# A change to a kernel

A Trainium2 kernel in raw Bass. Each change is traced through the code before it is run; then its result is given, and at the end why.

## The inputs

From the reference program:

~~~python
kernel_name = 'mk_cond_seq_d2_seqx_r4_9a159a'
~~~

The reference program's inputs, by name, type and shape:

~~~text
x: float32 [64, 64, 256]
cond_1024: float32 [64, 256]
mask_BxS_bf0: bool [64, 64]
L0_cond_Wqkv: float32 [256, 768]
L0_cond_Wproj: float32 [256, 256]
L0_cond_bproj: float32 [256]
L0_cond_W1: float32 [256, 1024]
L0_cond_b1: float32 [1024]
L0_cond_W2: float32 [1024, 256]
L0_cond_b2: float32 [256]
L0_cond_g1: float32 [256]
L0_cond_be1: float32 [256]
L0_cond_g2: float32 [256]
L0_cond_be2: float32 [256]
L0_cond_Wada: float32 [256, 1536]
L0_cond_bada: float32 [1536]
L1_cond_w_adaln1: float32 [512, 256]
L1_cond_b_adaln1: float32 [512]
L1_cond_w_adaln2: float32 [512, 256]
L1_cond_b_adaln2: float32 [512]
L1_cond_wq: float32 [256, 256]
L1_cond_bq: float32 [256]
L1_cond_wk: float32 [256, 256]
L1_cond_bk: float32 [256]
L1_cond_wv: float32 [256, 256]
L1_cond_bv: float32 [256]
L1_cond_wo: float32 [256, 256]
L1_cond_bo: float32 [256]
L1_cond_w1: float32 [1024, 256]
L1_cond_b1: float32 [1024]
L1_cond_w2: float32 [256, 1024]
L1_cond_b2: float32 [256]
~~~

## The kernel

This version passes the check below. Parts that the changes do not touch are left out, as marked.

~~~python
from contextlib import ExitStack
import numpy as np
import concourse.bass as bass
from concourse import mybir
F32 = mybir.dt.float32
BF16 = mybir.dt.bfloat16
U8 = mybir.dt.uint8
ALU = mybir.AluOpType
ACT = mybir.ActivationFunctionType
AX = mybir.AxisListType
P = 128
NSEQ, S, D = 64, 64, 256
H, HD = 16, 16
MLP = 1024
BS = 8
NB = NSEQ // BS
BT = BS * S
NT = BT // P
KT = D // P
MC = MLP // P
PAIRS = P // (2 * HD)
PP = H // 4
VW = 4 * HD + 2
# ... lines 24 to 28 left out
COLS = {}
for _name, _n in (("g1", 2), ("be1", 2), ("g2", 2), ("be2", 2), ("bada_sc_a", 2), ("bada_sh_a", 2),
                  ("bada_sc_m", 2), ("bada_sh_m", 2), ("b1_0", 8), ("sc1_1", 2), ("sh1_1", 2),
                  ("sc2_1", 2), ("sh2_1", 2), ("bq", 2), ("bk", 2), ("bv", 2), ("b1_1", 8),
# ... lines 33 to 35 left out
ROWS = ("bproj_0", "bproj_1", "b2_0", "b2_1", "bada_gt_a", "bada_gt_m")
class Step:
    def __init__(self, attn, mlp, nxt, before_attn=None, before_mlp=None, late=False):
        self.attn, self.mlp, self.nxt = attn, mlp, nxt
        self.before_attn, self.before_mlp, self.late = before_attn, before_mlp, late
def even_step(i):
    return Step((2 * i - 1, 0, i), (2 * i - 2, 1, i - 2), (2 * i, 1, i - 1), (1, i - 2), (0, i - 1))
def odd_step(i, last=False):
    nxt = (2 * i + 1, 1, i) if last else (2 * i + 1, 0, i + 1)
    return Step((2 * i, 1, i - 1), (2 * i - 1, 0, i), nxt, (0, i), (1, i - 2), late=last)
def schedule(eng, step):
    step(Step((0, 0, 0), None, (1, 0, 1)))
    step(Step((1, 0, 1), (0, 0, 0), (2, 1, 0), (0, 0), None, late=True))
# ... lines 49 to 56 left out
def wait(eng, sem, value):
    if isinstance(value, int) and value <= 0:
        return
    eng.wait_ge(sem, value)
def build(nc, a, out):
    with ExitStack() as ctx:
        def sb(name, shape, dt=F32):
            return ctx.enter_context(nc.sbuf_tensor(name, shape, dt))
        def sem(name):
            return ctx.enter_context(nc.semaphore(name))
# ... lines 67 to 70 left out
        causal = sb("causal", [P, S], BF16)
        cols = sb("cols", [P, NCOLS])
        rows = sb("rows", [P, len(ROWS), D])
        wqkv = [sb(f"wqkv{l}", [P, KT, 3 * D]) for l in range(2)]
        wproj = [sb(f"wproj{l}", [P, KT, D]) for l in range(2)]
        w1 = [sb(f"w1_{l}", [P, KT, MLP]) for l in range(2)]
        w2 = [sb(f"w2_{l}", [P, MC, D]) for l in range(2)]
        mod_mul = sb("mod_mul", [P, 2, 2, KT, NSEQ])
        mod_add = sb("mod_add", [P, 2, 2, KT, NSEQ])
# ... lines 80 to 82 left out
        condT = sb("condT", [P, KT, NSEQ])
        siluT = sb("siluT", [P, KT, NSEQ])
        col1 = sb("col1", [P, 8])
        gates = sb("gates", [NSEQ, 2, D])
# ... lines 87 to 93 left out
        xmT_a = sb("xmT_a", [P, KT, BT])
        stats_a_buf = sb("stats_a", [P, NT, 6])
# ... lines 96 to 98 left out
        qexp = sb("qexp", [P, KT, BS, PAIRS, S])
        kpar = sb("kpar", [P, KT, 2, BT])
        vals = sb("vals", [P, BS, PP, VW])
        probs = sb("probs", [P, 4, H // 2 * S])
        probsT = sb("probsT", [P, 2, H // 2 * S])
        row_max = sb("row_max", [P, 2, H // 2])
        recip = sb("recip", [P, 2, PP, 2])
        attn_n = sb("attn_n", [P, 2, PP, 2, HD])
        attnT = sb("attnT", [P, KT, BT])
        gated_a = sb("gated_a", [P, 2, D])
        pad_u8 = sb("pad_u8", [P, BT], U8)
        pad_bf = sb("pad_bf", [P, BT], BF16)
        gate_m = sb("gate_m", [P, NT, D])
        res_m = sb("res_m", [P, NT, D])
        xn_m = sb("xn_m", [P, NT, D])
        xmT_m = sb("xmT_m", [P, KT, BT])
        stats_m = sb("stats_m", [P, NT, 6])
        mv_m = sb("mv_m", [P, NT, 2])
        ve_m = sb("ve_m", [P, NT])
        rstd_m = sb("rstd_m", [P, NT])
        hid = sb("hid", [P, MC, BT])
        gated_m = sb("gated_m", [P, 2, D])
        tmp_mod = sb("tmp_mod", [P, 2, BT])
        wada = hid[:, 0:6, :].rearrange("p a b -> p (a b)").rearrange("p (k n) -> p k n", k=KT)
        wad1 = xmT_m[:, :, :].rearrange("p k n -> p (k n)").rearrange("p (k n) -> p k n", k=KT)
        wad2 = attnT[:, :, :].rearrange("p k n -> p (k n)").rearrange("p (k n) -> p k n", k=KT)
        bank_s = [ctx.enter_context(nc.psum_tensor(f"bank_s{i}", [P, 512], F32)) for i in range(2)]
# ... lines 126 to 131 stand in the diff
        wqkv_loaded, wproj_loaded, w1_loaded, w2_loaded = sems("wqkv_loaded"), sems("wproj_loaded"), sems("w1_loaded"), sems("w2_loaded")
        zeroed, setup_dve, setup_exp = sem("zeroed"), sem("setup_dve"), sem("setup_exp")
        bk_ready, pool_const = sem("bk_ready"), sem("pool_const")
        silu_ready, mods_done, gates_done, fold_done = sem("silu_ready"), sem("mods_done"), sem("gates_done"), sem("fold_done")
        tables_ready, gates_ready = sem("tables_ready"), sem("gates_ready")
        x_loaded, gate_a_loaded, gate_m_loaded = sem("x_loaded"), sem("gate_a_loaded"), sem("gate_m_loaded")
        pad_loaded, pad_ready = sem("pad_loaded"), sem("pad_ready")
        stored = sem("stored")
        stats_done_a, var_done_a, rstd_done_a, xn_done_a = sem("stats_done_a"), sem("var_done_a"), sem("rstd_done_a"), sem("xn_done_a")
        aggr_done_a = sem("aggr_done_a")
        xnT_done_a, mod_mul_a, mod_add_a = sem("xnT_done_a"), sem("mod_mul_a"), sem("mod_add_a")
        qk_done, v_done = sem("qk_done"), sem("v_done")
        q_act, q_dve, k_act, k_dve = sem("q_by_act"), sem("q_by_dve"), sem("k_by_act"), sem("k_by_dve")
        v_act, v_dve = sem("v_by_act"), sem("v_by_dve")
        scores_done, max_done, shifted, probs_ready = sem("scores_done"), sem("max_done"), sem("shifted"), sem("probs_ready")
        probsT_done, probsT_ready, pv_done, recip_done = sem("probsT_done"), sem("probsT_ready"), sem("pv_done"), sem("recip_done")
        attn_n_ready, attn_nT_done, attnT_ready = sem("attn_n_ready"), sem("attn_nT_done"), sem("attnT_ready")
# ... lines 149 to 162 left out
        def col(name, k=0):
            at = COLS[name][0] + k
            return cols[:, at:at + 1]
        def row(name):
            return rows[:, ROWS.index(name), :]
        block = ctx.enter_context(nc.Block())
        @block.sync
        def _(sp):
            def load_x(b):
                sp.dma_start(x_in[0][:, :, :], x_v[b]).then_inc(x_loaded, 16)
            def load_gate(which, dst, b, loaded):
                for s in range(2):
                    src = gate_v[which, b, s]
                    sp.dma_start(dst[s * S:(s + 1) * S, :, :], src.unsqueeze(0).to_broadcast([S, NT, D])).then_inc(loaded, 8 * 2)
            def load_pad(at):
                sp.dma_start(pad_u8[:, :], a["pad"][bass.ds(at, BT)].unsqueeze(0).to_broadcast([P, BT])).then_inc(pad_loaded, 16)
# ... lines 179 to 182 left out
            sp.dma_start(wada, a["wada"].rearrange("(k p) n -> p k n", p=P)).then_inc(wada_loaded, 16)
            sp.dma_start(wqkv[0][:, :, :], a["wqkv0"].rearrange("(k p) n -> p k n", p=P)).then_inc(wqkv_loaded[0], 16)
            sp.dma_start(identb[:, :], a["identb"]).then_inc(const_loaded, 16)
            sp.dma_start(causal[:, :], a["causal"]).then_inc(const_loaded, 16)
            sp.dma_start(rows[:, :, :], a["rows"].unsqueeze(0).to_broadcast([P, len(ROWS), D])).then_inc(rows_loaded, 16)
            sp.dma_start(wad1, a["wad1"].rearrange("(k p) n -> p k n", p=P)).then_inc(wad1_loaded, 16)
            sp.dma_start(wad2, a["wad2"].rearrange("(k p) n -> p k n", p=P)).then_inc(wad1_loaded, 16)
            for l in range(2):
                if l:
                    sp.dma_start(wqkv[l][:, :, :], a[f"wqkv{l}"].rearrange("(k p) n -> p k n", p=P)).then_inc(wqkv_loaded[l], 16)
                sp.dma_start(wproj[l][:, :, :], a[f"wproj{l}"].rearrange("(k p) n -> p k n", p=P)).then_inc(wproj_loaded[l], 16)
                sp.dma_start(w1[l][:, :, :], a[f"w1_{l}"].rearrange("(k p) n -> p k n", p=P)).then_inc(w1_loaded[l], 16)
                sp.dma_start(w2[l][:, :, :], a[f"w2_{l}"].rearrange("(k p) n -> p k n", p=P)).then_inc(w2_loaded[l], 16)
            sp.wait_ge(gates_ready, 2)
            sp.dma_start(gate_dram.rearrange("g s d -> s g d"), gates[:, :, :]).then_inc(stored, 16)
# ... lines 198 to 200 left out
            def step(st):
                if st.attn:
                    _, l, b = st.attn
                    more = not (isinstance(b, int) and b == NB - 1)
                    if st.nxt and st.nxt[1] == 1:
                        wait(sp, pad_ready, st.nxt[2])
# ... lines 207 to 209 left out
                    if st.nxt and st.nxt[1] == 1:
                        load_pad(st.nxt[2] * BT)
                if st.mlp:
                    _, lm, bm = st.mlp
                    if lm == 1:
                        wait(sp, mlp_out[1], NT * (bm + 1))
                        sp.dma_start(out_v[bm], x_out[:, :, :]).then_inc(stored, 16)
# ... lines 217 to 219 left out
                if st.mlp and lm == 0 and not (isinstance(bm, int) and bm == NB - 1):
                    wait(sp, down_gated, NT * (bm + 1))
                    load_gate(1, gate_m, bm + 1, gate_m_loaded)
            schedule(sp, step)
            sp.wait_ge(stored, 16 * (NB + 1))
        @block.tensor
        def _(pe):
            seen = set()
            def first_use(sem_, value=16):
                if sem_.name not in seen:
                    seen.add(sem_.name)
                    pe.wait_ge(sem_, value)
            def norm_transposes(which, n, xn, xn_done, done, banks, free):
                wait(pe, xn_done, NT * (n + 1))
                for k in range(KT):
                    free(k)
# ... lines 236 to 242 stand in the diff
                norm_transposes("a", n, xn_a, xn_done_a, xnT_done_a, bank_s, free)
            def transposes_m(m):
                def free(k):
                    if m_before[0] is not None:
                        lp, bp = m_before[0]
                        wait(pe, down_read[lp], NT * bp + 3 + k)
                norm_transposes("m", m, xn_m, xn_done_m, xnT_done_m, bank_l, free)
            m_before = [None]
            def qkv(n, l):
                first_use(wqkv_loaded[l])
# ... lines 253 to 290 stand in the diff
                pe.matmul(bank[:, :].rearrange("p (g k) -> p g k", k=S), identb[:, :], mask.unsqueeze(1).to_broadcast([P, H // 2, S]), start=True, stop=False)
                for j in range(KT):
                    for u in range(2):
                        pp = 2 * j + u
                        mm = pe.matmul(bank[:, pp * P:(pp + 1) * P].rearrange("p (e k) -> p e k", e=2), qexp[:, j, s, 2 * u:2 * u + 2, :].rearrange("p a q -> p (a q)"),
                                       kpar[:, j, :, s * S:(s + 1) * S], start=False, stop=(pp == PP - 1))
# ... lines 297 to 310 stand in the diff
                    if s >= 2:
                        wait(pe, proj_read[l], NT * before[2] + s // 2)
                    elif before[0] is not None:
                        wait(pe, proj_read[before[0]], NT * (before[1] + 1))
                for pp in range(PP):
                    mm = pe.matmul(bank_o[s % 2][:, pp * VW:(pp + 1) * VW], probsT[:, s % 2, pp * P:(pp + 1) * P], vals[:, s, pp, :], start=True, stop=True)
                mm.then_inc(pv_done, 1)
            def attn_transpose(n, s):
                wait(pe, attn_n_ready, 16 * n + 2 * s + 2)
                pe.transpose(bank_o[s % 2][:, OT0:OT0 + P], attn_n[:, s % 2, :, :, :].rearrange("p a e d -> p (a e d)"), ident[:, :]).then_inc(attn_nT_done, 1)
            def project(n, l, t):
                first_use(wproj_loaded[l])
                wait(pe, attnT_ready, BS * n + 2 * t + 2)
                for k in range(KT):
                    mm = pe.matmul(bank_o[0][:, 0:D], attnT[:, k, t * P:(t + 1) * P], wproj[l][:, k, :], start=(k == 0), stop=(k == KT - 1))
                mm.then_inc(proj_done, 1)
            def up(m, l, c):
                first_use(w1_loaded[l])
                if c == 0:
                    wait(pe, mod_add_m, KT * (m + 1))
                    wait(pe, mod_mul_m, KT * (m + 1))
                if c >= 2:
                    wait(pe, gelu_done, MC * m + c - 1)
# ... lines 334 to 350 stand in the diff
            for which, at in enumerate((1, 0, 4, 3)):
                for j in range(KT):
                    for k in range(KT):
                        c0 = at * D + j * P
                        o0 = (which * KT + j) * NSEQ
                        mm = pe.matmul(bank_s[0][:, o0:o0 + NSEQ], wada[:, k, c0:c0 + P], siluT[:, k, :], start=(k == 0), stop=(k == KT - 1))
# ... lines 357 to 363 stand in the diff
                w = (wad1, wad2)[which // 2]
                for j in range(KT):
                    for k in range(KT):
                        c0 = (which % 2) * D + j * P
                        o0 = (which * KT + j) * NSEQ
                        mm = pe.matmul(bank_l[0][:, o0:o0 + NSEQ], w[:, k, c0:c0 + P], condT[:, k, :], start=(k == 0), stop=(k == KT - 1))
# ... lines 370 to 376 stand in the diff
                    n, l, b = st.attn
                    before = (*(st.before_attn or (None, None)), b)
                    qkv(n, l)
                if st.mlp:
                    m, lm, bm = st.mlp
                    if isinstance(m, int) and m == 0:
                        pe.wait_ge(tables_ready, 2)
                    transposes_m(m)
                if not st.attn:
                    for c in range(MC):
                        up(m, lm, c)
                    for t in range(NT):
                        down(m, lm, bm, t)
                    return
                for s in (0, 1):
                    scores(n, l, b, s)
                if isinstance(n, int) and n == 0:
                    first_use(wproj_loaded[1])
                    for k in range(KT):
                        mm = pe.matmul(bank_l[1][:, 0:D], bv_wide[:, k, :], wproj[1][:, k, :], start=(k == 0), stop=(k == KT - 1))
                    mm.then_inc(fold_done, 1)
                if st.mlp:
                    for c in range(MC // 2):
                        up(m, lm, c)
                for g in range(1, BS // 2):
                    for s in (2 * g, 2 * g + 1):
# ... lines 403 to 444 stand in the diff
            schedule(pe, step)
        @block.vector
        def _(dve):
            def stats(n, x, arrived, st_, mv, ve, done, aggr, var, read):
                for t in range(NT):
                    arrived(t)
                    dve.bn_stats(st_[:, t, :], x[:, t, :]).then_inc(done, 1)
                wait(dve, done, NT * (n + 1))
                wait(dve, read, NT * n)
                dve.memset(carrier[:, :], 0.0)
                for t in range(NT):
                    dve.bn_aggr(mv[:, t, :], st_[:, t, :]).then_inc(aggr, 1)
                wait(dve, aggr, NT * (n + 1))
                dve.tensor_scalar(ve[:, :], mv[:, :, 1], EPS, None, ALU.add).then_inc(var, 1)
            def normalise(n, x, mv, rstd, xn, rstd_done, xnT_done, done):
                wait(dve, rstd_done, n + 1)
                wait(dve, xnT_done, KT * n)
                for t in range(NT):
                    dve.tensor_scalar(xn[:, t, :], x[:, t, :], mv[:, t, 0:1], rstd[:, t:t + 1], ALU.subtract, ALU.mult).then_inc(done, 1)
            def modulate(n, l, b, norm, banks, xmT, xnT_done, mul, add):
                for k in range(KT):
                    wait(dve, xnT_done, KT * n + k + 1)
                    if norm == 1:
                        wait(dve, up_done, MC * n)
                    else:
                        wait(dve, v_done, NT * n)
                    src = banks[k][:, :].rearrange("p (s q) -> p s q", q=S)
                    tmp = tmp_mod[:, k, :].rearrange("p (s q) -> p s q", q=S)
                    factor = mod_mul[:, l, norm, k, bass.ds(BS * b, BS)].unsqueeze(2).to_broadcast([P, BS, S])
                    dve.tensor_tensor(tmp, src, factor, ALU.mult).then_inc(mul, 1)
                for k in range(KT):
                    wait(dve, mul, KT * n + k + 1)
                    tmp = tmp_mod[:, k, :].rearrange("p (s q) -> p s q", q=S)
                    term = mod_add[:, l, norm, k, bass.ds(BS * b, BS)].unsqueeze(2).to_broadcast([P, BS, S])
                    dve.tensor_tensor(xmT[:, k, :].rearrange("p (s q) -> p s q", q=S), tmp, term, ALU.add).then_inc(add, 1)
            def stats_a(n, l, b):
                def arrived(t):
                    if l == 0:
                        wait(dve, x_loaded, 16 * (b + 1))
                    else:
                        wait(dve, mlp_out[0], NT * b + t + 1)
                stats(n, x_in[l], arrived, stats_a_buf, mv_a, ve_a, stats_done_a, aggr_done_a, var_done_a, xn_done_a)
            def normalise_a(n, l):
                normalise(n, x_in[l], mv_a, rstd_a, xn_a, rstd_done_a, xnT_done_a, xn_done_a)
            def modulate_a(n, l, b):
                modulate(n, l, b, 0, bank_s, xmT_a, xnT_done_a, mod_mul_a, mod_add_a)
            def stats_mlp(m, l, b):
                stats(m, x_attn[l], lambda t: wait(dve, attn_out[l], NT * b + t + 1), stats_m, mv_m, ve_m, stats_done_m, aggr_done_m, var_done_m, xn_done_m)
            def normalise_mlp(m, l):
                normalise(m, x_attn[l], mv_m, rstd_m, xn_m, rstd_done_m, xnT_done_m, xn_done_m)
            def queries(n, l, j):
                wait(dve, qk_done, 4 * n + 2 * j + 1)
# ... lines 497 to 503 stand in the diff
                        i = dve.tensor_scalar(dst, src, cols[r, COLS["bq"][0] + j:COLS["bq"][0] + j + 1], None, ALU.add)
                    i.then_inc(q_dve, 1)
            def keys(n, l):
# ... lines 507 to 520 stand in the diff
            def pad_mask(n, b):
                wait(dve, pad_loaded, 16 * (b + 1))
                wait(dve, scores_done, BS * n)
                dve.tensor_scalar(pad_bf[:, :], pad_u8[:, :], MASKED, None, ALU.mult).then_inc(pad_ready, 1)
            def shift(n, s):
                bank = bank_s[s % 2][:, :].rearrange("p (g k) -> p g k", k=S)
                wait(dve, scores_done, BS * n + s + 1)
                dve.tensor_reduce(row_max[:, s % 2, :], bank, AX.X, ALU.max).then_inc(max_done, 1)
                wait(dve, max_done, BS * n + s + 1)
                wait(dve, probsT_done, BS * n + s - 3)
                dve.tensor_tensor(probs[:, s % 4, :].rearrange("p (g k) -> p g k", k=S), bank, row_max[:, s % 2, :].unsqueeze(2).to_broadcast([P, H // 2, S]),
                                  ALU.subtract).then_inc(shifted, 1)
            def divide(n, s):
                bank = bank_o[s % 2][:, 0:PP * VW].rearrange("p (a w) -> p a w", a=PP)
                wait(dve, pv_done, BS * n + s + 1)
                dve.reciprocal(recip[:, s % 2, :, :], bank[:, :, 4 * HD:4 * HD + 2]).then_inc(recip_done, 1)
                wait(dve, recip_done, BS * n + s + 1)
                wait(dve, attn_nT_done, BS * n + s - 1)
                for b in range(2):
                    r = slice(b * S, (b + 1) * S)
                    src = bank[r, :, b * 2 * HD:(b + 1) * 2 * HD].rearrange("p a (e d) -> p a e d", e=2)
                    dve.tensor_tensor(attn_n[r, s % 2, :, :, :], src, recip[r, s % 2, :, :].unsqueeze(3).to_broadcast([S, PP, 2, HD]), ALU.mult).then_inc(attn_n_ready, 1)
            def add_projection(n, l, b, t):
                wait(dve, proj_done, NT * n + t + 1)
                if l == 0:
                    wait(dve, gate_a_loaded, 32 * (b + 1))
                    dve.tensor_tensor(gated_a[:, t % 2, :], bank_o[0][:, 0:D], gate_a[:, t, :], ALU.mult).then_inc(proj_gated, 1)
                    wait(dve, proj_gated, NT * b + t + 1)
                    src = gated_a[:, t % 2, :]
                else:
                    src = bank_o[0][:, 0:D]
                wait(dve, res_a_ready[l], NT * b + t + 1)
                wait(dve, res_m_ready[l], NT * b)
                dve.tensor_tensor(x_attn[l][:, t, :], src, res_a[:, t, :], ALU.add).then_inc(attn_out[l], 1)
            def add_down(m, l, b, t):
                wait(dve, down_done, NT * m + t + 1)
                if l == 0:
                    wait(dve, gate_m_loaded, 32 * (b + 1))
                    dve.tensor_tensor(gated_m[:, t % 2, :], bank_l[t % 2][:, 0:D], gate_m[:, t, :], ALU.mult).then_inc(down_gated, 1)
                    wait(dve, down_gated, NT * b + t + 1)
                    src = gated_m[:, t % 2, :]
                    wait(dve, res_a_ready[1], NT * b)
                else:
                    src = bank_l[t % 2][:, 0:D]
                    wait(dve, stored, 16 * (b + 1))
                wait(dve, res_m_ready[l], NT * b + t + 1)
                dve.tensor_tensor(mlp_dst[l][:, t, :], src, res_m[:, t, :], ALU.add).then_inc(mlp_out[l], 1)
            dve.memset(qexp[:, :, :, :, :], 0.0).then_inc(zeroed, 1)
            dve.memset(vals[:, :, :, :], 0.0).then_inc(zeroed, 1)
            dve.wait_ge(setup_exp, 1)
            dve.tensor_scalar(siluT[:, :, :], siluT[:, :, :], 1.0, None, ALU.add).then_inc(setup_dve, 1)
            dve.wait_ge(setup_dve, 1)
            dve.reciprocal(siluT[:, :, :], siluT[:, :, :]).then_inc(setup_dve, 1)
            dve.wait_ge(setup_dve, 2)
            dve.tensor_tensor(siluT[:, :, :], siluT[:, :, :], condT[:, :, :], ALU.mult).then_inc(silu_ready, 1)
            dve.wait_ge(zeroed, 2)
            for e in range(2):
                i = dve.memset(vals[e * S:(e + 1) * S, :, :, 4 * HD + e:4 * HD + e + 1], 1.0)
            i.then_inc(zeroed, 1)
            stats_a(0, 0, 0)
            normalise_a(0, 0)
            dve.wait_ge(cols_loaded, 16)
            for i, name in enumerate(("bada_sc_a", "bada_sc_m", "sc1_1", "sc2_1")):
                at = COLS[name][0]
                dve.tensor_scalar(col1[:, 2 * i:2 * i + 2], cols[:, at:at + 2], 1.0, None, ALU.add).then_inc(setup_dve, 1)
            dve.wait_ge(setup_dve, 6)
            dve.wait_ge(mods_done, 1)
            n_tab = 6
            for norm, (g, be, sh) in enumerate((("g1", "be1", "bada_sh_a"), ("g2", "be2", "bada_sh_m"))):
                for k in range(KT):
                    sc_ps = bank_s[0][:, (2 * norm * KT + k) * NSEQ:(2 * norm * KT + k + 1) * NSEQ]
                    sh_ps = bank_s[0][:, ((2 * norm + 1) * KT + k) * NSEQ:((2 * norm + 1) * KT + k + 1) * NSEQ]
                    one = col1[:, 2 * norm + k:2 * norm + k + 1]
                    dve.tensor_scalar(mod_mul[:, 0, norm, k, :], sc_ps, one, col(g, k), ALU.add, ALU.mult).then_inc(setup_dve, 1)
                    dve.tensor_scalar(tmp_mod[:, k, norm * NSEQ:(norm + 1) * NSEQ], sc_ps, one, col(be, k), ALU.add, ALU.mult).then_inc(setup_dve, 1)
                    n_tab += 2
                    dve.wait_ge(setup_dve, n_tab)
                    i = dve.scalar_tensor_tensor(out=mod_add[:, 0, norm, k, :], in0=sh_ps, scalar=col(sh, k), in1=tmp_mod[:, k, norm * NSEQ:(norm + 1) * NSEQ],
                                                 op0=ALU.add, op1=ALU.add)
            i.then_inc(tables_ready, 1)
            dve.wait_ge(tables_ready, 1)
            modulate_a(0, 0, 0)
# ... lines 603 to 609 stand in the diff
                    sc_ps = bank_l[0][:, (2 * norm * KT + k) * NSEQ:(2 * norm * KT + k + 1) * NSEQ]
                    sh_ps = bank_l[0][:, ((2 * norm + 1) * KT + k) * NSEQ:((2 * norm + 1) * KT + k + 1) * NSEQ]
                    dve.tensor_scalar(mod_mul[:, 1, norm, k, :], sc_ps, col1[:, 4 + 2 * norm + k:5 + 2 * norm + k], None, ALU.add)
                    i = dve.tensor_scalar(mod_add[:, 1, norm, k, :], sh_ps, col(sh, k), None, ALU.add)
            i.then_inc(tables_ready, 1)
            dve.wait_ge(tables_ready, 2)
            def step(st):
                if st.mlp:
                    m, lm, bm = st.mlp
                if not st.attn:
                    stats_mlp(m, lm, bm)
                    normalise_mlp(m, lm)
                    modulate(m, lm, bm, 1, bank_l, xmT_m, xnT_done_m, mod_mul_m, mod_add_m)
                    for t in range(NT):
                        add_down(m, lm, bm, t)
                    return
                n, l, b = st.attn
# ... lines 627 to 629 left out
                if st.mlp:
                    stats_mlp(m, lm, bm)
                queries(n, l, 1)
                keys(n, l)
                if st.mlp:
                    normalise_mlp(m, lm)
                for t in range(NT):
                    values(n, t)
                if st.mlp:
                    modulate(m, lm, bm, 1, bank_l, xmT_m, xnT_done_m, mod_mul_m, mod_add_m)
                shift(n, 0)
                shift(n, 1)
                if isinstance(n, int) and n == 0:
                    dve.wait_ge(fold_done, 1)
                    dve.tensor_tensor(row("bproj_1"), bank_l[1][:, 0:D], row("bproj_1"), ALU.add).then_inc(tables_ready, 1)
                for g in range(1, BS // 2):
                    shift(n, 2 * g)
                    shift(n, 2 * g + 1)
                    if g == 2 and st.nxt and not st.late:
                        stats_a(*st.nxt)
                    if g == 3 and st.nxt and not st.late:
                        normalise_a(st.nxt[0], st.nxt[1])
                    if st.mlp and g == 2:
                        add_down(m, lm, bm, 0)
                    divide(n, 2 * g - 2)
                    divide(n, 2 * g - 1)
# ... lines 656 to 671 stand in the diff
            def queries(n, l, j):
                wait(act, qk_done, 4 * n + 2 * j + 1)
                wait(act, scores_done, BS * n)
# ... lines 675 to 690 stand in the diff
            def exps(n, s):
                wait(act, shifted, BS * n + s + 1)
                act.activation(probs[:, s % 4, :], probs[:, s % 4, :], ACT.Exp, scale=SCALE).then_inc(probs_ready, 1)
            def read_probsT(n, s):
                wait(act, probsT_done, BS * n + s + 1)
                wait(act, pv_done, BS * n + s - 1)
                act.activation(probsT[:, s % 2, :], bank_t[s % 2][:, :], ACT.Copy).then_inc(probsT_ready, 1)
            def read_attnT(n, s):
                wait(act, attn_nT_done, BS * n + s + 1)
                if s == 0:
                    wait(act, proj_done, NT * n)
                act.activation(attnT[:, :, s * S:(s + 1) * S], bank_o[s % 2][:, OT0:OT0 + P].rearrange("p (k q) -> p k q", k=KT), ACT.Copy).then_inc(attnT_ready, 1)
            def gelu(m, l, c):
                wait(act, up_done, MC * m + c + 1)
                if c == 0:
                    wait(act, down_done, NT * m)
                act.activation(hid[:, c, :], bank_l[c % 2][:, :], ACT.Gelu, bias=col(f"b1_{l}", c)).then_inc(gelu_done, 1)
            act.wait_ge(cond_loaded, 16)
            act.activation(siluT[:, :, :], condT[:, :, :], ACT.Exp, scale=-1.0).then_inc(setup_exp, 1)
            act.wait_ge(cols_loaded, 16)
            for e, name in enumerate(("even", "odd")):
                act.activation(bk_par[:, e:e + 1], col("bk"), ACT.Identity, scale=col(name)).then_inc(bk_ready, 1)
            act.wait_ge(bk_ready, 2)
            act.wait_ge(zeroed, 3)
            def step(st):
                if st.mlp:
                    m, lm, bm = st.mlp
                if not st.attn:
                    for c in range(MC):
                        gelu(m, lm, c)
                    return
                n, l, b = st.attn
                queries(n, l, 0)
                keys(n, l)
# ... lines 725 to 735 stand in the diff
                    exps(n, 2 * g)
                    exps(n, 2 * g + 1)
                    if st.mlp and g == 1:
                        for c in (4, 5, 6):
                            gelu(m, lm, c)
                    read_attnT(n, 2 * g - 2)
                    read_attnT(n, 2 * g - 1)
                    if st.mlp and g == 1:
                        gelu(m, lm, 7)
                read_probsT(n, 6)
                read_probsT(n, 7)
                read_attnT(n, 6)
                read_attnT(n, 7)
            schedule(act, step)
        @block.gpsimd
        def _(pool):
# ... lines 752 to 755 left out
            def residual(l, b, kind, before):
                x, res, gate, loaded, ready, gated, bias = (
# ... lines 758 to 761 left out
                if l == 0:
                    wait(pool, loaded, 32 * (b + 1))
                    for t in range(NT):
                        pool.tensor_tensor(res[:, t, :], gate[:, t, :], bias, ALU.mult).then_inc(gated, 1)
# ... lines 766 to 768 left out
                elif kind == "a":
# ... lines 770 to 772 left out
                for t in range(NT):
                    pool.tensor_tensor(res[:, t, :], x[:, t, :], res[:, t, :] if l == 0 else bias, ALU.add).then_inc(ready[l], 1)
# ... lines 775 to 778 left out
            def step(st):
                if st.mlp:
                    m, lm, bm = st.mlp
                    rstd(m, ve_m, rstd_m, var_done_m, xn_done_m, rstd_done_m)
                if st.attn:
                    if isinstance(st.attn[0], int) and st.attn[0] == 2:
                        pool.wait_ge(tables_ready, 3)
                    residual(st.attn[1], st.attn[2], "a", st.before_attn)
                if st.mlp:
                    residual(lm, bm, "m", st.before_mlp)
                if st.nxt:
                    rstd(st.nxt[0], ve_a, rstd_a, var_done_a, xn_done_a, rstd_done_a)
# ... lines 791 to 793 left out
def by_pair_parity(w):
    w = np.asarray(w)
    return w.reshape(PP, 2, 2 * HD, -1).transpose(1, 0, 2, 3).reshape(w.shape)
def kernel(**inputs):
# ... lines 798 to 805 left out
    vectors = {
# ... lines 807 to 809 left out
        "bq": L1["bq"], "bk": L1["bk"], "bv": by_pair_parity(L1["bv"]), "b1_1": L1["b1"],
# ... lines 811 to 813 left out
    q, k = np.arange(P)[:, None] % S, np.arange(S)[None, :]
    arrays = {
        "x": v["x"].reshape(NSEQ * S, D),
# ... lines 817 to 819 left out
        "rows": np.stack([L0["bproj"], L1["bo"], L0["b2"], L1["b2"], bada[2], bada[5]]),
# ... lines 821 to 823 left out
        "wada": L0["Wada"],
# ... lines 825 to 828 left out
        "w2_0": L0["W2"], "w2_1": L1["w2"].T,
# ... lines 830 to 833 left out
    out = nc.dram_tensor("out", (NSEQ * S, D), F32, kind="ExternalOutput").ap()
    build(nc, aps, out)
    r = run_bass_kernel_spmd(nc, [{f"in_{k_}": x for k_, x in arrays.items()}], core_ids=[0])
    return r.results[0]["out"].reshape(NSEQ, S, D)
~~~

## The check

Each version is built for the chip and then run in the instruction-level simulator with its race detector on. The run must end, and the outputs must be finite and agree with the reference within bounds. A version can fail by a data race, a semaphore race, a deadlock, NaN or inf, wrong values, a read of memory that it has not written, or a refusal by the build. The simulator fills memory that was never written with NaN and refuses most reads of bytes that still belong to an earlier tile.

## Change 1, to the kernel above

~~~diff
--- before.py
+++ after.py
@@ -126,6 +126,8 @@
         bank_t = [ctx.enter_context(nc.psum_tensor(f"bank_t{i}", [P, 512], F32)) for i in range(2)]
         bank_o = [ctx.enter_context(nc.psum_tensor(f"bank_o{i}", [P, 512], F32)) for i in range(2)]
         bank_l = [ctx.enter_context(nc.psum_tensor(f"bank_l{i}", [P, 512], F32)) for i in range(2)]
+        q_bank, k_bank = (bank_t[0], bank_s[0]), (bank_t[1], bank_s[1])
+        v_at = (bank_o[1][:, 0:D], bank_o[1][:, D:2 * D], bank_t[0][:, 0:D], bank_t[1][:, 0:D])
         gate_dram = nc.dram_tensor("gate_table", [2, NSEQ, D], F32, kind="Internal").ap()
         const_loaded, cond_loaded, cols_loaded = sem("const_loaded"), sem("cond_loaded"), sem("cols_loaded")
         rows_loaded, wada_loaded, wad1_loaded = sem("rows_loaded"), sem("wada_loaded"), sem("wad1_loaded")
@@ -236,7 +238,7 @@
                     for t in range(NT):
                         mm = pe.transpose(banks[k][:, t * P:(t + 1) * P], xn[:, t, k * P:(k + 1) * P], ident[:, :])
                     mm.then_inc(done, 1)
-            def transposes_a(n, l, b, after_step=None):
+            def transposes_a(n, after_step=None):
                 def free(k):
                     if after_step is not None:
                         wait(pe, shifted, BS * after_step + 7 + k)
@@ -253,38 +255,29 @@
                 wait(pe, mod_add_a, KT * (n + 1))
                 wait(pe, mod_mul_a, KT * (n + 1))
                 for j in range(KT):
-                    for c in range(2):
-                        if j == 1 and c == 0:
-                            wait(pe, q_act, 4 * n + 2)
-                            wait(pe, q_dve, 4 * n + 2)
-                        if j == 1 and c == 1:
-                            wait(pe, k_act, 2 * n + 2)
+                    for c, bank in enumerate((q_bank[j], k_bank[j])):
                         for k in range(KT):
                             at = c * D + j * P
-                            mm = pe.matmul(bank_s[c][:, :], wqkv[l][:, k, at:at + P], xmT_a[:, k, :], start=(k == 0), stop=(k == KT - 1))
+                            mm = pe.matmul(bank[:, :], wqkv[l][:, k, at:at + P], xmT_a[:, k, :], start=(k == 0), stop=(k == KT - 1))
                         mm.then_inc(qk_done, 1)
                 for t in range(NT):
-                    if t == 0:
-                        wait(pe, q_act, 4 * n + 4)
-                        wait(pe, q_dve, 4 * n + 4)
-                    elif t == 1:
-                        wait(pe, k_dve, 2 * n + 2)
-                    else:
-                        wait(pe, v_act, 8 * n + 2 * (t - 1))
-                        wait(pe, v_dve, 8 * n + 2 * (t - 1))
+                    if t == 2:
+                        wait(pe, q_act, 4 * n + 2)
+                        wait(pe, q_dve, 4 * n + 2)
+                    if t == 3:
+                        wait(pe, k_act, 2 * n + 2)
                     for k in range(KT):
-                        mm = pe.matmul(bank_s[t % 2][:, 0:D], xmT_a[:, k, t * P:(t + 1) * P], wqkv[l][:, k, 2 * D:3 * D], start=(k == 0), stop=(k == KT - 1))
+                        mm = pe.matmul(v_at[t], xmT_a[:, k, t * P:(t + 1) * P], wqkv[l][:, k, 2 * D:3 * D], start=(k == 0), stop=(k == KT - 1))
                     mm.then_inc(v_done, 1)
             def scores(n, l, b, s):
                 if s == 0:
                     if l == 1:
                         wait(pe, pad_ready, b + 1)
                     wait(pe, q_act, 4 * n + 4)
+                    wait(pe, q_dve, 4 * n + 4)
+                    wait(pe, k_act, 2 * n + 2)
                     wait(pe, k_dve, 2 * n + 2)
-                if s < 2:
-                    wait(pe, v_act, 8 * n + 6 + 2 * s)
-                    wait(pe, v_dve, 8 * n + 6 + 2 * s)
-                else:
+                if s >= 2:
                     wait(pe, shifted, BS * n + s - 1)
                 bank = bank_s[s % 2]
                 mask = causal[:, :] if l == 0 else pad_bf[:, s * S:(s + 1) * S]
@@ -297,14 +290,17 @@
                 mm.then_inc(scores_done, 1)
             def probs_transposes(n, s):
                 wait(pe, probs_ready, BS * n + s + 1)
-                wait(pe, probsT_ready, BS * n + s - 1)
+                if s < 2:
+                    wait(pe, v_act, 8 * n + 6 + 2 * s)
+                    wait(pe, v_dve, 8 * n + 6 + 2 * s)
+                else:
+                    wait(pe, probsT_ready, BS * n + s - 1)
                 for pp in range(PP):
                     mm = pe.transpose(bank_t[s % 2][:, pp * P:(pp + 1) * P], probs[:, s % 4, pp * P:(pp + 1) * P], ident[:, :])
                 mm.then_inc(probsT_done, 1)
             def pv(n, l, s, before):
-                if s == 0:
-                    wait(pe, v_act, 8 * n + 8)
-                    wait(pe, v_dve, 8 * n + 8)
+                if isinstance(n, int) and n == 0 and s == 0:
+                    pe.wait_ge(gates_ready, 2)
                 wait(pe, probsT_ready, BS * n + s + 1)
                 wait(pe, attnT_ready, BS * n + s - 1)
                 if s % 2 == 0:
@@ -334,17 +330,16 @@
                 for k in range(KT):
                     mm = pe.matmul(bank_l[c % 2][:, :], w1[l][:, k, c * P:(c + 1) * P], xmT_m[:, k, :], start=(k == 0), stop=(k == KT - 1))
                 mm.then_inc(up_done, 1)
-            def down(m, l, b, t, halves=(0, 1)):
+            def down(m, l, b, t, first=0, end=MC):
                 first_use(w2_loaded[l])
-                if 0 in halves:
+                if first == 0:
                     if t < 2:
                         wait(pe, gelu_done, MC * (m + 1))
                     else:
                         wait(pe, down_read[l], NT * b + t - 1)
-                for half in halves:
-                    for c in range(half * MC // 2, (half + 1) * MC // 2):
-                        mm = pe.matmul(bank_l[t % 2][:, 0:D], hid[:, c, t * P:(t + 1) * P], w2[l][:, c, :], start=(c == 0), stop=(c == MC - 1))
-                if 1 in halves:
+                for c in range(first, end):
+                    mm = pe.matmul(bank_l[t % 2][:, 0:D], hid[:, c, t * P:(t + 1) * P], w2[l][:, c, :], start=(c == 0), stop=(c == MC - 1))
+                if end == MC:
                     mm.then_inc(down_done, 1)
             pe.wait_ge(silu_ready, 1)
             pe.wait_ge(wada_loaded, 16)
@@ -357,7 +352,7 @@
             mm.then_inc(mods_done, 1)
             for g, at in enumerate((2, 5)):
                 for k in range(KT):
-                    mm = pe.matmul(bank_t[0][0:NSEQ, g * D:(g + 1) * D], siluT[:, k, :], wada[:, k, at * D:(at + 1) * D], start=(k == 0), stop=(k == KT - 1))
+                    mm = pe.matmul(bank_o[0][0:NSEQ, g * D:(g + 1) * D], siluT[:, k, :], wada[:, k, at * D:(at + 1) * D], start=(k == 0), stop=(k == KT - 1))
             mm.then_inc(gates_done, 1)
             pe.wait_ge(wad1_loaded, 32)
             for which in range(4):
@@ -370,7 +365,7 @@
             mm.then_inc(mods_done, 1)
             pe.wait_ge(const_loaded, 48)
             pe.wait_ge(tables_ready, 1)
-            transposes_a(0, 0, 0)
+            transposes_a(0)
             def step(st):
                 m_before[0] = st.before_mlp
                 if st.attn:
@@ -403,42 +398,45 @@
                         scores(n, l, b, s)
                     for s in (2 * g - 2, 2 * g - 1):
                         probs_transposes(n, s)
-                    if st.mlp:
-                        if g == 1:
-                            up(m, lm, 4)
-                            up(m, lm, 5)
-                        else:
-                            down(m, lm, bm, 2 * g - 4, (0, 1) if g == 2 else (0,))
+                    if st.mlp and g == 1:
+                        up(m, lm, 4)
+                        up(m, lm, 5)
+                    elif st.mlp:
+                        down(m, lm, bm, 0 if g == 2 else 2, 0, MC if g == 2 else 4)
                     for s in (2 * g - 2, 2 * g - 1):
                         pv(n, l, s, before)
-                    if st.mlp:
-                        if g == 1:
-                            up(m, lm, 6)
-                        elif g == 2:
-                            down(m, lm, bm, 1, (0,))
-                        else:
-                            down(m, lm, bm, 2, (1,))
+                    if st.mlp and g == 1:
+                        up(m, lm, 6)
+                    elif st.mlp and g == 2:
+                        down(m, lm, bm, 1, 0, 4)
+                    elif st.mlp:
+                        down(m, lm, bm, 2, 4, 6)
                     for s in (2 * g - 2, 2 * g - 1):
                         attn_transpose(n, s)
-                    if st.mlp:
-                        if g == 1:
-                            up(m, lm, 7)
-                        elif g == 2:
-                            down(m, lm, bm, 1, (1,))
+                    if st.mlp and g == 1:
+                        up(m, lm, 7)
+                    elif st.mlp and g == 2:
+                        down(m, lm, bm, 1, 4, MC)
+                    elif st.mlp:
+                        down(m, lm, bm, 2, 6, MC)
                     project(n, l, g - 1)
                 for s in (6, 7):
                     probs_transposes(n, s)
-                if st.mlp:
-                    down(m, lm, bm, 3, (0,))
+                if st.nxt and not st.late:
+                    transposes_a(st.nxt[0], after_step=n)
+                if st.mlp:
+                    down(m, lm, bm, 3, 0, 4)
                 for s in (6, 7):
                     pv(n, l, s, before)
                 if st.mlp:
-                    down(m, lm, bm, 3, (1,))
-                if st.nxt:
-                    transposes_a(st.nxt[0], st.nxt[1], st.nxt[2], after_step=n)
+                    down(m, lm, bm, 3, 4, MC if st.late else 6)
                 for s in (6, 7):
                     attn_transpose(n, s)
+                if st.mlp and not st.late:
+                    down(m, lm, bm, 3, 6, MC)
                 project(n, l, 3)
+                if st.nxt and st.late:
+                    transposes_a(st.nxt[0], after_step=n)
             bv_wide = cols[:, COLS["bv"][0]:COLS["bv"][0] + KT].unsqueeze(2).to_broadcast([P, KT, P])
             pe.wait_ge(cols_loaded, 16)
             pe.wait_ge(zeroed, 3)
@@ -497,7 +495,7 @@
                 wait(dve, scores_done, BS * n)
                 for pr in (2, 3):
                     r = slice(32 * pr, 32 * pr + 32)
-                    dst, src = qexp[r, j, :, pr, :], bank_s[0][r, :].rearrange("p (s q) -> p s q", q=S)
+                    dst, src = qexp[r, j, :, pr, :], q_bank[j][r, :].rearrange("p (s q) -> p s q", q=S)
                     if l == 0:
                         i = dve.tensor_copy(dst, src)
                     else:
@@ -507,14 +505,14 @@
                 wait(dve, qk_done, 4 * n + 4)
                 for e, name in enumerate(("even", "odd")):
                     if l == 0:
-                        i = dve.tensor_scalar(kpar[:, 1, e, :], bank_s[1][:, :], col(name), None, ALU.mult)
+                        i = dve.tensor_scalar(kpar[:, 1, e, :], k_bank[1][:, :], col(name), None, ALU.mult)
                     else:
-                        i = dve.tensor_scalar(kpar[:, 1, e, :], bank_s[1][:, :], col("bk", 1), col(name), ALU.add, ALU.mult)
+                        i = dve.tensor_scalar(kpar[:, 1, e, :], k_bank[1][:, :], col("bk", 1), col(name), ALU.add, ALU.mult)
                     i.then_inc(k_dve, 1)
             def values(n, t):
-                wait(dve, v_done, NT * n + t + 1)
+                wait(dve, v_done, NT * n + max(t + 1, 2))
                 wait(dve, pv_done, BS * n)
-                src = bank_s[t % 2][S:2 * S, 0:D].rearrange("p (a b e d) -> p a b e d", a=PP, b=2, e=2)
+                src = v_at[t][S:2 * S, :].rearrange("p (a b e d) -> p a b e d", a=PP, b=2, e=2)
                 for e in range(2):
                     dst = vals[e * S:(e + 1) * S, 2 * t + 1, :, 0:4 * HD].rearrange("p a (b e d) -> p a b e d", b=2, e=2)
                     dve.tensor_copy(dst[:, :, :, e, :], src[:, :, :, e, :]).then_inc(v_dve, 1)
@@ -603,7 +601,7 @@
             dve.wait_ge(gates_done, 1)
             dve.wait_ge(rows_loaded, 16)
             for g, name in enumerate(("bada_gt_a", "bada_gt_m")):
-                dve.tensor_tensor(gates[:, g, :], bank_t[0][0:NSEQ, g * D:(g + 1) * D], rows[0:NSEQ, ROWS.index(name), :], ALU.add).then_inc(gates_ready, 1)
+                dve.tensor_tensor(gates[:, g, :], bank_o[0][0:NSEQ, g * D:(g + 1) * D], rows[0:NSEQ, ROWS.index(name), :], ALU.add).then_inc(gates_ready, 1)
             dve.wait_ge(mods_done, 2)
             for norm, sh in enumerate(("sh1_1", "sh2_1")):
                 for k in range(KT):
@@ -656,16 +654,18 @@
                     if st.mlp and g >= 2:
                         add_down(m, lm, bm, g - 1)
                     add_projection(n, l, b, g - 1)
+                if st.nxt and not st.late:
+                    modulate_a(*st.nxt)
                 divide(n, 6)
                 divide(n, 7)
                 if st.mlp:
                     add_down(m, lm, bm, 3)
-                if st.nxt:
-                    if st.late:
-                        stats_a(*st.nxt)
-                        normalise_a(st.nxt[0], st.nxt[1])
+                if st.late:
+                    stats_a(*st.nxt)
+                    normalise_a(st.nxt[0], st.nxt[1])
+                add_projection(n, l, b, 3)
+                if st.late:
                     modulate_a(*st.nxt)
-                add_projection(n, l, b, 3)
             schedule(dve, step)
         @block.scalar
         def _(act):
@@ -675,16 +675,16 @@
                 for pr in (0, 1):
                     r = slice(32 * pr, 32 * pr + 32)
                     bias = 0.0 if l == 0 else cols[r, COLS["bq"][0] + j:COLS["bq"][0] + j + 1]
-                    act.activation(qexp[r, j, :, pr, :], bank_s[0][r, :].rearrange("p (s q) -> p s q", q=S), ACT.Identity, bias=bias).then_inc(q_act, 1)
+                    act.activation(qexp[r, j, :, pr, :], q_bank[j][r, :].rearrange("p (s q) -> p s q", q=S), ACT.Identity, bias=bias).then_inc(q_act, 1)
             def keys(n, l):
                 wait(act, qk_done, 4 * n + 2)
                 for e, name in enumerate(("even", "odd")):
                     bias = 0.0 if l == 0 else bk_par[:, e:e + 1]
-                    act.activation(kpar[:, 0, e, :], bank_s[1][:, :], ACT.Identity, bias=bias, scale=col(name)).then_inc(k_act, 1)
+                    act.activation(kpar[:, 0, e, :], k_bank[0][:, :], ACT.Identity, bias=bias, scale=col(name)).then_inc(k_act, 1)
             def values(n, t):
-                wait(act, v_done, NT * n + t + 1)
+                wait(act, v_done, NT * n + max(t + 1, 2))
                 wait(act, pv_done, BS * n)
-                src = bank_s[t % 2][0:S, 0:D].rearrange("p (a b e d) -> p a b e d", a=PP, b=2, e=2)
+                src = v_at[t][0:S, :].rearrange("p (a b e d) -> p a b e d", a=PP, b=2, e=2)
                 for e in range(2):
                     dst = vals[e * S:(e + 1) * S, 2 * t, :, 0:4 * HD].rearrange("p a (b e d) -> p a b e d", b=2, e=2)
                     act.activation(dst[:, :, :, e, :], src[:, :, :, e, :], ACT.Copy).then_inc(v_act, 1)
@@ -725,11 +725,11 @@
                 queries(n, l, 1)
                 for t in range(NT):
                     values(n, t)
+                if st.mlp:
+                    for c in range(MC // 2):
+                        gelu(m, lm, c)
                 exps(n, 0)
                 exps(n, 1)
-                if st.mlp:
-                    for c in range(MC // 2):
-                        gelu(m, lm, c)
                 for g in range(1, BS // 2):
                     read_probsT(n, 2 * g - 2)
                     read_probsT(n, 2 * g - 1)
~~~

### Trace

1. Hunks, in the diff's order.
- Setup: `q_bank = (bank_t[0], bank_s[0])`, `k_bank = (bank_t[1], bank_s[1])`, `v_at` = two halves of `bank_o[1]`, then `bank_t[0]`, `bank_t[1]`.
- `transposes_a`: signature only.
- `qkv`: Q and K go to four banks; V goes to `v_at[t]`; the waits at j==1, t==0 and t==1 go; t==2 waits `q_act`/`q_dve` at 4n+2; t==3 waits `k_act` at 2n+2.
- `scores`: gains `q_dve`, `k_act`; loses `v_act`/`v_dve`.
- `probs_transposes`: s<2 waits `v_act`/`v_dve` instead of `probsT_ready`.
- `pv`: loses the V waits; gains `gates_ready >= 2` at n=0.
- `down`: `first`/`end` replace `halves`.
- Setup gates matmul and its DVE reader: `bank_t[0]` becomes `bank_o[0]`.
- PE step: `transposes_a` moves before `pv(6,7)` (not late) or after `project(n,l,3)` (late); `down` is split.
- DVE and ACT `queries`, `keys`, `values`: new sources; `v_done` wait becomes `NT*n + max(t+1, 2)`.
- DVE step: `modulate_a` moves before `divide(n,6)` (not late) or after `add_projection(...,3)` (late).
- ACT step: gelu 0..3 move ahead of `exps(n,0)`.

2. Constants and legality. NT=4, KT=2, MC=8, BS=8, PP=4, VW=66. No new allocation. Each V output is 256 fp32 columns, inside one bank. Per step, `q_act` gains 4 (two `queries`), `k_act` 2, `k_dve` 2, `v_act` and `v_dve` 8.

3. Two V groups in `bank_o[1]`. t=1 starts with `start=True` after t=0's group has issued both matmuls. The Trainium skill, PSUM, states that this flag clears bits and leaves data, and that matmuls complete in program order. t=0's result survives. Both readers wait `v_done >= 4n+2`, so no read of the bank overlaps t=1's write. ACT reads partitions 0..63 and DVE 64..127, different quadrants.

4. V at t=2, t=3. `bank_t[0]` held Q j=0: `q_act >= 4n+2` and `q_dve >= 4n+2` cover both readers (DVE's `queries(n,l,0)` lies in left-out lines 627 to 629). `bank_t[1]` held K j=0, read only by ACT `keys`: `k_act >= 2n+2` covers it.

5. `scores` s=0,1 write `bank_s`, holding Q j=1 and K j=1. At n=0: `q_act>=4`, `q_dve>=4`, `k_act>=2`, `k_dve>=2`. All readers of both banks and all writers of `qexp`, `kpar` are covered.

6. `probs_transposes` s=0 waits V counts 8n+6 (t=2's readers of `bank_t[0]`), s=1 waits 8n+8 (`bank_t[1]`). Both precede `pv(0)` on PE, so `vals` is complete and `bank_o[1]` is drained before `pv(1)`. The dropped `probsT_ready` wait is implied by the previous step's `pv(7)`, which waited `probsT_ready >= 8(n-1)+8`. That same wait frees `bank_t` for the new Q/K j=0 writes.

7. Who last read `bank_o[1]` before V t=0 of step n? `divide(n-1,7)` on DVE and `read_attnT(n-1,7)` on ACT. `attn_transpose(n-1,7)` waits `attn_n_ready >= 16(n-1)+16`; `project(n-1,l,3)` waits `attnT_ready >= 8(n-1)+8`. Both precede `qkv(n)` on PE, which closes it.

8. Gates in `bank_o[0]`. The first later write is `pv(0,0,0)`, behind `pe.wait_ge(gates_ready, 2)`. Q j=0 at n=0 now meets a `bank_t[0]` with no setup reader left.

9. Early `transposes_a` and `modulate_a` (not late). `free(k)` waits `shifted >= 8n+7+k`, so `bank_s[k]` is drained. PE waits `xn_done_a`, produced at DVE g==3, whose earlier instructions need only scores 6,7 and PE work of g<=2. DVE's `modulate_a` needs `xnT_done_a`, issued before `pv(6)`; `divide(6)` follows. No cycle. `xmT_a` is guarded by `wait(dve, v_done, NT * n)`.

10. Does `tmp_mod` stay ordered between the two modulates? The MLP `modulate` adds of step n read it; `up` at c=0 waits `mod_add_m`; DVE's `add_down(0)` waits `down_done`, which follows; `modulate_a` comes after. Conversely, `qkv(n+1)` waits `mod_add_a`, and DVE `queries` waits `qk_done` before the MLP modulate. Both directions are semaphore-ordered.

11. Does next step's `qkv` touch `bank_o[0]` while `add_projection(n,l,b,3)` reads it? It writes `bank_t`, `bank_s`, `bank_o[1]` only. `pv(0)` waits `proj_read[before[0]]`.

12. Late step, n=1, attn (1,0,1), mlp (0,0,0), nxt (2,1,0). DVE: `divide(7)`, `add_down(3)` needs `down_done >= 4`, issued by `down(...,3,4,MC)` before the attention transposes. `stats_a` waits `mlp_out[0] >= t+1`, all issued on DVE already. `normalise_a` needs pool's `rstd`, which follows `residual(0,1,"a")` and `residual(0,0,"m")`; the DVE order up to here is unchanged from the passing code. `add_projection(1,0,1,3)` needs `proj_done >= 8`; `project(3)` now precedes `transposes_a`, and needs only ACT's `read_attnT(7)`. `modulate_a` then gets `xnT_done_a`. The chain is acyclic.

13. `down` splits. t=2: 0..3 at g=3, 4..5, 6..7 with `stop` at c=7 and one `down_done`. Nothing else writes `bank_l[0]` between. t=3 in `bank_l[1]` likewise, four increments per step. t=2 waits `down_read >= 4b+1` (add_down 0, DVE g==2), t=3 waits `4b+2` (add_down 1, g==2). Not late: `add_down(3)` follows `divide(7)` on DVE; `down(3,6,8)` follows `attn_transpose(7)`, which needs only `divide(7)`. At g=3, `down(2,6,8)` follows transposes 4,5, which need `divide(4,5)`, issued before `add_down(2)`. No cycle.

14. Gelu ahead of exps. gelu 0 waits `up_done >= 8m+1`. PE reaches `up(0)` after `transposes_m` and scores 0,1; it needs `mod_add_m` from DVE, which needs `values` (v_done) and `xnT_done_m`. `up(2)`, `up(3)` need gelu 0,1 only. None of this waits on `probs_ready`. At n=1 the bank `bank_l[1]` fold was read in step 0 on DVE; its ordering against `transposes_m` goes through `xn_done_m` and later DVE waits, untouched by the diff.

15. Same-bank reads by ACT and DVE. Q banks: ACT quadrants 0,1, DVE 2,3. `bank_t[1]` K by ACT alone, `bank_s[1]` K by DVE alone. `bank_o[0]`: `add_projection(g-1)` against ACT's `read_attnT(2g-2)` is ordered by `project`'s `attnT_ready` wait. The definition of `proj_read`/`down_read` lies in left-out lines 149 to 162.

16. Weighing. Every removed wait has a replacement or an implied earlier wait on PE, and no reordered queue forms a cycle. The riskiest new access is V t=0 writing `bank_o[1]` with no wait of its own; it is closed by `wait(pe, attnT_ready, BS * n + 2 * t + 2)` in the previous step's `project(n,l,3)` together with `attn_transpose`'s `attn_n_ready` wait. The forecast is a pass, with the residual risk in the left-out schedule and pool lines.

Verdict before the run: it passes the check (chance of passing: 77 in 100).

### Result

The version passed the check.

## Why change 1 passed

A near version failed with a data race:

~~~text
PsumBankConflict: PSUM bank conflict (core 0): DVE READ(bank_o1) and the earlier PE WRITE(bank_o1) both use PSUM bank 5, partitions 64-95, and nothing orders them: the earlier instruction is PE instruction #56 and engine DVE is only synchronized with PE instructions through #54.
Prior Instruction I-228 :  PE Matmult out=[dt.float32@bank_o1_set+256:[[512, 128], [1, 256]]] in=[dt.float32@wqkv0_set+1280:[[1536, 128], [1, 256]], dt.float32@xmT_a_set+640:[[1024, 128], [1, 128]]] start_tensor_calc=False stop_tensor_calc=True tile_size=(128, 128) tile_position=(0, 0)  update:S[v_done]++1
[cut]
~~~

From that version to this one:

~~~diff
--- before.py
+++ after.py
@@ -511,5 +511,5 @@
                     i.then_inc(k_dve, 1)
             def values(n, t):
-                wait(dve, v_done, NT * n + t + 1)
+                wait(dve, v_done, NT * n + max(t + 1, 2))
                 wait(dve, pv_done, BS * n)
                 src = v_at[t][S:2 * S, :].rearrange("p (a b e d) -> p a b e d", a=PP, b=2, e=2)
@@ -683,5 +683,5 @@
                     act.activation(kpar[:, 0, e, :], k_bank[0][:, :], ACT.Identity, bias=bias, scale=col(name)).then_inc(k_act, 1)
             def values(n, t):
-                wait(act, v_done, NT * n + t + 1)
+                wait(act, v_done, NT * n + max(t + 1, 2))
                 wait(act, pv_done, BS * n)
                 src = v_at[t][0:S, :].rearrange("p (a b e d) -> p a b e d", a=PP, b=2, e=2)
~~~

The tightest place is `v_at`: tiles t=0 and t=1 share `bank_o[1]`, columns `0:D` and `D:2 * D`, and `qkv` issues t=1's matmuls straight after t=0's with no wait. The deciding rule is in the Trainium skill, PSUM: two engines must not use one bank and quadrant at once, even at different columns. The message applies the same rule.

The line that holds is `wait(dve, v_done, NT * n + max(t + 1, 2))`, with its ACT twin. At t=0 the reader waits for `4n + 2`, the increment on t=1's last matmul.

The near version waited `NT * n + t + 1`. The message names I-228, which writes `bank_o1_set+256` with `stop_tensor_calc=True` and `S[v_done]++1`: the last matmul of t=1, PE #56. DVE was synchronized only through #54, two matmuls earlier, the end of t=0. The printed part of the message does not name the DVE instruction; it is likely the t=0 copy of `v_at[t][S:2 * S, :]`, whose partitions include 64-95. ACT's read of `[0:S, :]` likely had the same gap; no run of a version with only that wait unrepaired is shown.

In the earlier kernel `t + 1` sufficed because `bank_s[t % 2]` put t=0 and t=1 in different banks. The simulator pass settles nothing about the chip.

The trace in hindsight. Step 3 decided it: "Both readers wait `v_done >= 4n+2`" closes exactly the conflict that the near version shows. Step 16 ranked the unguarded V t=0 write as riskiest; the near version's failure lay instead in the t=0 read against t=1's write. Step 4 rested on left-out lines for DVE's first `queries`, steps 11, 13 and 15 on the unprinted `proj_read` and `down_read`, step 12 on partly printed pool code, and step 14's fold ordering was asserted without a quoted wait value. The pass settles these doubts, and the left-out schedule, for the checker only.

To carry over. When a change packs two matmul outputs into different columns of one PSUM bank and issues the second's matmuls straight after the first's with no wait, check that the reader of the first waits for the semaphore value of the second's last matmul. A per-tile wait carried over from a layout with alternating banks comes one increment short.
